# A change to a kernel

A Trainium2 kernel in raw Bass. Each change is traced through the code before it is run; then its result is given, and at the end why.

## The inputs

From the reference program:

~~~python
kernel_name = 'mk_adaln_attn_ffn_d1_seqx_r8_f5a783'
~~~

The reference program's inputs, by name, type and shape:

~~~text
x: float32 [32, 32, 512]
itok_Bx16_0_63: int32 [32, 16]
itok_B_207_1644: int32 [32]
itok_B_14_62: int32 [32]
L0_cond_Wq: float32 [4096, 512]
L0_cond_Wk: float32 [1024, 512]
L0_cond_Wv: float32 [1024, 512]
L0_cond_Wo: float32 [512, 4096]
L0_cond_q_norm_w: float32 [128]
L0_cond_k_norm_w: float32 [128]
L0_cond_k_cache: float32 [64, 32, 8, 128]
L0_cond_v_cache: float32 [64, 32, 8, 128]
L0_attn_Lambda_ri: float32 [64, 2]
L0_attn_p_ri: float32 [64, 2]
L0_attn_q_ri: float32 [64, 2]
L0_attn_Vc_ri: float32 [64, 64, 2]
L0_attn_Ct_ri: float32 [1, 64, 2]
L0_attn_Bp: float32 [64, 1]
L0_attn_D: float32 [1]
L0_attn_log_step: float32 [1]
L0_cond2_W: float32 [512, 512]
L0_cond2_b: float32 [512]
L0_cond2_lora_A: float32 [64, 512, 16]
L0_cond2_lora_B: float32 [64, 512, 16]
L0_ffn_W: float32 [512, 512]
L0_ffn_b: float32 [512]
L0_ffn_Wq: float32 [256, 512]
L0_ffn_Wk: float32 [256, 512]
L0_ffn_A: float32 [8, 16, 512]
L0_ffn_Bm: float32 [8, 512, 16]
~~~

## The kernel

This version passes the check below. Parts that the changes do not touch are left out, as marked.

~~~python
from contextlib import ExitStack
import numpy as np
import concourse.bass as bass
from concourse import mybir
F32 = mybir.dt.float32
F32R = mybir.dt.float32r
I32 = mybir.dt.int32
ALU = mybir.AluOpType
ACT = mybir.ActivationFunctionType
AX = mybir.AxisListType
ds = bass.ds
P = 128
BATCH, SEQ, HID = 32, 32, 512
D, HQ, HK = 128, 32, 8
PAGES, PSIZE, NPP = 64, 32, 16
LC = NPP * PSIZE
LK = LC + SEQ
PRING = 4
HALVES = 2
HB = BATCH // HALVES
HT = HB * SEQ
TILES = HT // P
KC = HID // P
GU = 4
UNITS = HK // GU
NS = GU - 1
NSB = UNITS * NS
SLOTS = 4
NSTATE = 64
RANK, NLORA = 16, 64
EXPERTS, DK = 8, 32
GRP = P // RANK
NGRP = HB // GRP
BLOCKS = 24
PROJ = 12 * TILES
KU = 2 * TILES
NQK = 10 * TILES
LAG = 6
STEPS = HB * HK
QUADS = STEPS // GU
BIG = 2.0 ** 100
MAGIC = 12582912.0
TWO_PI = 2.0 * np.pi
# ... lines 44 to 46 left out
PI_LO = 3.14159250
EPS = 1e-6
SCALE = 1.0 / float(np.sqrt(D))
LORA_SCALING = 2.0
IN_RANGE = "the block table names pages of the cache"
SPLIT = 9
CONST_PARTS = [("ident", P), ("iota", LC), ("invf", D // 2), ("seqpos", 1), ("lmask", GRP * SEQ),
               ("opr", 4), ("opi", 4), ("omr", 4), ("omi", 4)]
CONST_AT = {}
# ... lines 56 to 59 left out
NCONST = _at
def w_count(n):
    return 16 * (BLOCKS // SLOTS - (n % SLOTS == 0))
def w_landed(n):
    return 16 * (n // SLOTS + (n % SLOTS != 0))
# ... lines 65 to 67 left out
    def put(name, a):
        c[:, CONST_AT[name][0]:CONST_AT[name][1]] = a
# ... lines 70 to 84 left out
def build(nc, xT_d, w_d, amat_d, bmT_d, kpages_d, vpages_d, lA_d, lB_d, rows_d, vcT_d, bp_d, dls_d,
          norm_d, bias_d, table_d, lens_d, lens_td, ids_d, const_d, dft_d, out_d):
    kn_d = nc.dram_tensor("k_new", (BATCH, UNITS, D, GU * SEQ), F32, kind="Internal").ap()
    vn_d = nc.dram_tensor("v_new", (BATCH, GU * SEQ, UNITS * D), F32, kind="Internal").ap()
    kp_t = nc.dram_tensor("conv_kernel", (2 * HID,), F32, kind="Internal")
    kp_d = kp_t.ap()
    with ExitStack() as ctx:
        def sb(name, shape, dt=F32):
            return ctx.enter_context(nc.sbuf_tensor(name, shape, dt))
        def sem(name):
            return ctx.enter_context(nc.semaphore(name))
        PS = ctx.enter_context(nc.psum_tensor("PS", [P, 8 * 512], F32))
        def bank(n):
            return PS[:, 512 * n:512 * (n + 1)]
        KSZ, VSZ = (NPP + 1) * HK * PSIZE, 4 * HK * D + UNITS * D
        KVSZ = 18944
        with nc.sbuf_tensor("qo_parts", [P, HB * HQ * SEQ], F32R) as qo_parts, \
                nc.sbuf_tensor("ring_parts", [P, SLOTS * KC * 512], F32R) as ring_parts, \
                nc.sbuf_tensor("kv_parts", [P, KVSZ], F32R) as kv_parts:
# ... lines 104 to 135 left out
        def con(name):
            a, b = CONST_AT[name]
            return consts[:, a:b]
        ident = con("ident")
        oT = qo[:, :].rearrange("p (b n t) -> p b n t", b=HB, n=HQ)
        oT_lo = qo_parts[:, :].rearrange("p (b n t) -> p b n t", b=HB, n=HQ)
        def slot_lo(n):
            return ring_parts[:, n * 2048:(n + 1) * 2048].rearrange("p (c n) -> p c n", c=KC)
        def slot(n):
            return ring[:, n * 2048:(n + 1) * 2048].rearrange("p (c n) -> p c n", c=KC)
        def prob(n):
            at = 2 * 2048 + (n - 1) * LK
            return prob0[:, :] if n == 0 else ring[:, at:at + LK]
        prob_new = ring[:, 2 * 2048 + 3 * LK:2 * 2048 + 3 * LK + UNITS * P].rearrange("p (u x) -> p u x", u=UNITS)
        def kbuf(u):
            return kv[:, u * KSZ:(u + 1) * KSZ].rearrange("p (j g t) -> p j g t", g=HK, t=PSIZE)
        def kbuf_lo(u):
            return kv_parts[:, u * KSZ:(u + 1) * KSZ].rearrange("p (j g t) -> p j g t", g=HK, t=PSIZE)
        def vbuf(u):
            at = 2 * KSZ + u * VSZ
            return kv[:, at:at + 4 * HK * D].rearrange("p (c n) -> p c n", c=4)
        def vnew(u):
            at = 2 * KSZ + u * VSZ + 4 * HK * D
            return kv[:, at:at + UNITS * D]
# ... lines 160 to 171 left out
        def v_stage(col, m):
            return stage[:, m % 2, :] if col else first_stage[:, m, :]
# ... lines 174 to 180 left out
        def part(at, n):
            return qo[:, at:at + n]
        uT = [mask[:, 0, 0:LC], mask[:, 1, 0:LC], probT[:, 0, :], probT[:, 1, :]]
        x1T = part(2048, 2048).rearrange("p (c n) -> p c n", c=KC)
# ... lines 185 to 188 left out
        cond_hi = kv_parts[:, 9216:11264].rearrange("p (c n) -> p c n", c=KC)
        x1_hi = kv_parts[:, 11264:13312].rearrange("p (c n) -> p c n", c=KC)
        x1_lo = [k_hi[:, 0, 0:512], k_hi[:, 1, 0:512],
                 q_hi[:, :, :].rearrange("p u x -> p (u x)")[:, 0:512],
                 q_lo[:, :, :].rearrange("p u x -> p (u x)")[:, 0:512]]
# ... lines 194 to 202 left out
        def scratch(n):
            free[0] += n
            return kv[:, free[0] - n:free[0]]
# ... lines 206 to 221 left out
        S = scratch(32).rearrange("p (r v c) -> p r v c", r=2, v=4)
# ... lines 223 to 226 left out
        NANG = TILES * D // 2
# ... lines 228 to 237 left out
        w_in = [sem(f"w_in{n}") for n in range(SLOTS)]
# ... lines 239 to 259 left out
        chi_ready = sem("chi_ready")
        clo_ready = sem("clo_ready")
        x1hi_ready = sem("x1hi_ready")
        x1lo_ready = sem("x1lo_ready")
# ... lines 264 to 335 left out
        sp_past, pool_past, dve_past = sem("sp_past"), sem("pool_past"), sem("dve_past")
# ... lines 337 to 339 left out
        NMISC = 3 + 2 + 4
        @block.sync
        def _(sp):
# ... lines 343 to 345 left out
            def load_w(h, n, i=0):
                if n < 4:
                    sp.wait_ge(w_free, h * (BLOCKS // 2) + n + 1)
                elif n < 16:
                    sp.wait_ge(proj_ready, h * PROJ + i * (4 * TILES) + (n - 3) * TILES)
                else:
                    sp.wait_ge(w_free, h * (BLOCKS // 2) + n - 11)
                if n == 20:
                    sp.wait_ge(kp_out, 16)
                    src = bass.AP(kp_t, 1, [[1, P], [P, KC], [1, HID]])
                    sp.dma_start(slot(n % SLOTS), src).then_inc(w_in[n % SLOTS], 16)
                    return
                m = n if n < 20 else n - 1
                src = w_d[ds(i * SLOTS + m, 1), :, :].rearrange("a p n -> (a p) n")
                sp.dma_start(ring[:, (n % SLOTS) * 2048:(n % SLOTS + 1) * 2048], src)\
                    .then_inc(w_in[n % SLOTS], 16)
            def load_first(h):
                if h:
                    sp.wait_ge(w_free, h * (BLOCKS // 2) + 1)
                for c in range(KC):
                    rows = slice(c * P, (c + 1) * P)
                    sp.dma_start(xA[:, c, :], xT_d[rows, h * HT:(h + 1) * HT]).then_inc(x_in[c], 16)
                    sp.dma_start(slot(0)[:, c, :], w_d[0, :, c * 512:(c + 1) * 512]).then_inc(w_first_in[c], 16)
                    if not h and c == 1:
                        for r in range(4):
# ... lines 371 to 382 left out
            with sp.Fori(0, HALVES) as h:
# ... lines 384 to 390 left out
                def page_registers(b):
                    _, pages = nc.values_load_multi_w_load_instructions(
                        table[0:1, ds(b * NPP, NPP)], engines=(mybir.EngineType.SP,),
                        min_val=0, max_val=PAGES - 1, skip_runtime_bounds_check_because=IN_RANGE)
                    return pages
                def load_key_pages(par, pages, first, last):
                    for j in range(first, last):
                        sp.dma_start(kbuf(par)[:, j, :, :].rearrange("p g t -> p (g t)"),
                                     kpages_d[ds(pages[j], 1), :, :].rearrange("a p n -> (a p) n"))\
                            .then_inc(k_in[par], 16)
                def load_new_keys(b, par):
                    sp.dma_start(kbuf(par)[:, NPP, :, :].rearrange("p (u g) t -> p u (g t)", u=UNITS),
                                 kn_d[ds(h * HB + b, 1), :, :, :].rearrange("a u p n -> p (a u) n"))\
                        .then_inc(k_in[par], 16)
                def load_new_values(b, par, landed):
                    sp.dma_start(vnew(par),
                                 vn_d[ds(h * HB + b, 1), :, :].rearrange("o (t a) n -> (o a) t n", a=GU))\
                        .then_inc(landed, 16)
                value_order = [4 * c + a for c in range(4) for a in (0, 2, 1, 3)]
                def load_value_page(par, j, page):
                    sp.dma_start(vbuf(par)[32 * (j % 4):32 * (j % 4) + 32, j // 4, :],
                                 vpages_d[ds(page, 1), :, :].rearrange("a p n -> (a p) n"))\
                        .then_inc(v_in[par], 16)
                def load_kv(b, par):
                    pages = page_registers(b)
                    sp.wait_ge(k_free, h * HB + b - 1)
                    load_key_pages(par, pages, 0, NPP)
                    sp.wait_ge(v_free, h * (HB - 1) + b - 1)
                    for j in value_order:
                        load_value_page(par, j, pages[j])
# ... lines 421 to 457 left out
                                      bass.AP(rows_d.tensor, 0, [[0, P], [1, 6 * NSTATE]])),
                                     (svec[:, 7, :], bass.AP(rows_d.tensor, 6 * NSTATE, [[0, P], [1, NSTATE]])),
                                     (svec[:, 9, :], bass.AP(rows_d.tensor, 7 * NSTATE, [[0, P], [1, NSTATE]]))]:
                        sp.dma_start(dst, src).then_inc(space_in, 16)
                load_w(h, 15)
                sp.wait_ge(new_turned, QUADS * (h + 1))
                sp.sem_inc(sp_past, 1)
                load_w(h, 14)
                sp.wait_ge(o_done, QUADS * (h + 1))
                sp.sem_inc(sp_past, 1)
                with sp.If(h < 1):
                    sp.dma_start(dft.rearrange("p r c n -> p (r c n)"), dft_d).then_inc(dft_in, 16)
                sp.dma_start(xD, xT_d[:, ds(h * HT, HT)].rearrange("(c p) t -> p c t", p=P))\
                    .then_inc(last_in, 16)
                sp.dma_start(amat.rearrange("p c n -> p (c n)"), amat_d).then_inc(last_in, 16)
                sp.dma_start(bmT, bmT_d).then_inc(last_in, 16)
                for b in range(HB):
                    which = sp.value_load(ids[0:1, ds(h * HB + b, 1)], min_val=0, max_val=NLORA - 1)
                    sp.dma_start(lA[:, b, :, :].rearrange("p c r -> p (c r)"),
                                 lA_d[ds(which, 1), :, :].rearrange("a p n -> (a p) n"))\
                        .then_inc(lora_in, 16)
                    sp.dma_start(lB[(b % GRP) * RANK:(b % GRP + 1) * RANK, b // GRP, :],
                                 lB_d[ds(which, 1), :, :].rearrange("a r n -> (a r) n"))\
                        .then_inc(lora_in, 16)
                for n in range(16, BLOCKS):
                    if n == 20:
                        with sp.If(h < 1):
                            sp.wait_ge(krow_ready, 3)
                            sp.dma_start(kp_d.rearrange("(a n) -> a n", a=1), krow).then_inc(kp_out, 16)
                    load_w(h, n)
                with sp.If(h < 1):
                    sp.dma_start(table[:, :], table_d[:, HB * NPP:]).then_inc(table_in, 16)
                    load_first(1)
                    for n in range(1, 3):
                        load_w(1, n)
                for o in range(KC):
                    sp.wait_ge(out_ready, KC * (h + 1) + o + 1)
                    sp.dma_start(out_d[o * P:(o + 1) * P, ds(h * HT, HT)], outT[:, o, :]).then_inc(out_done, 16)
                with sp.If(h < 1):
                    load_w(1, 3)
                sp.wait_ge(out_done, 16 * KC * (h + 1))
                sp.sem_inc(half_free, 1)
            sp.wait_ge(out_done, 16 * KC * HALVES)
        @block.gpsimd
        def _(pool):
            def lower_of(h, n, c, i=0):
                pool.wait_ge(bhi_ready, h * PROJ + i * (4 * KC) + n * KC + c + 1)
                pool.sem_inc(pool_past, 1)
                nc.gpsimd.tensor_tensor(slot_lo(n % SLOTS)[:, c, :], slot(n % SLOTS)[:, c, :],
                                        block_hi[:, (n % 2) * KC + c, :], ALU.subtract)\
                    .then_inc(blo_ready, 1)
            for c in range(KC):
                lower_of(0, 0, c)
            with pool.Fori(0, HALVES) as h:
                def lower(n, c, i=0):
                    lower_of(h, n, c, i)
                for c in range(KC):
                    lower(1, c)
                for n in range(KU):
                    lower(2 + n // TILES, n % TILES)
                with pool.Fori(0, 2) as i:
                    for n in range(4 * TILES):
                        lower(4 + n // TILES, n % TILES, i)
                def scale_probs(b, g, early=False):
                    u, a = g // GU, g % GU
                    pool.wait_ge(rinv_ready, h * STEPS + b * HK + g + 1)
                    if a == 0 and not early:
                        pool.wait_ge(new_turned, h * QUADS + b * UNITS + u - 1)
                    pool.sem_inc(pool_past, 1)
                    main, new = prob(g % PRING)[:, 0:LC], prob(g % PRING)[:, LC:LK]
                    nc.gpsimd.tensor_scalar(prob_new[:, u, a * SEQ:(a + 1) * SEQ], new, rinv[:, g:g + 1], 1.0,
                                            ALU.mult, ALU.mult).then_inc(new_scaled, 1)
                    nc.gpsimd.tensor_scalar(main, main, rinv[:, g:g + 1], 1.0, ALU.mult, ALU.mult)\
                        .then_inc(p_ready, 1)
                def lower_key(b, par, g):
                    e = g // GU * NS + g % GU
                    pool.wait_ge(khi_ready, (h * HB + b) * NSB + e + 1)
                    pool.sem_inc(pool_past, 1)
                    nc.gpsimd.tensor_tensor(
                        kbuf_lo(par)[:, :, g, :], kbuf(par)[:, :, g, :],
                        k_hi[:, e % 2, :].rearrange("p (j t) -> p j t", t=PSIZE), ALU.subtract)\
                        .then_inc(klo_ready, 1)
                def lower_keys(b, par, first, last=False):
                    if first:
                        lower_key(b, par, 0)
                    for g in range(HK):
                        if g % GU == NS and g < HK - 1:
                            lower_key(b, par, g + 1)
                        elif g == HK - 1 and not last:
                            lower_key(b + 1, 1 - par, 0)
                        elif 0 < g % GU < NS:
                            lower_key(b, par, g)
                        if g >= 2:
                            scale_probs(b, g - 2, first)
                        elif not first:
                            scale_probs(b - 1, g - 2 + HK)
                lower_keys(0, 0, True)
                with pool.Fori(0, HB // 2 - 1) as bb:
                    lower_keys(bb * 2 + 1, 1, False)
                    lower_keys(bb * 2 + 2, 0, False)
                lower_keys(HB - 1, 1, False, True)
                for g in range(HK - 2, HK):
                    scale_probs(HB - 1, g)
                for head in range(HQ):
                    n, a = head // 4, head % 4
                    pool.wait_ge(whi_ready, h * HQ + head + 1)
                    pool.sem_inc(pool_past, 1)
                    nc.gpsimd.tensor_tensor(slot_lo(n % SLOTS)[:, a, :], slot(n % SLOTS)[:, a, :],
                                            whi[:, a, :], ALU.subtract).then_inc(wlo_ready, 1)
                for c in range(KC):
                    pool.wait_ge(chi_ready, h * KC + c + 1)
                    pool.sem_inc(pool_past, 1)
                    nc.gpsimd.tensor_tensor(slot_lo(1)[:, c, :], slot(1)[:, c, :], cond_hi[:, c, :], ALU.subtract)\
                        .then_inc(clo_ready, 1)
                for n in range(2 * KC):
                    pool.wait_ge(lhi_ready, h * (2 * KC) + n + 1)
                    pool.sem_inc(pool_past, 1)
                    nc.gpsimd.tensor_tensor(slot_lo(2 + n // KC)[:, n % KC, :], slot(2 + n // KC)[:, n % KC, :],
                                            last_hi[:, n // KC, n % KC, :], ALU.subtract)\
                        .then_inc(llo_ready, 1)
                with pool.If(h < 1):
                    for c in range(KC):
                        lower_of(1, 0, c)
        @block.scalar
        def _(act):
            for dst, src in [(consts[:, :], const_d),
                             (lens_bi[:, :], bass.AP(lens_d.tensor, 0, [[0, P], [1, BATCH]])),
                             (normw[:, :, :].rearrange("p a n -> p (a n)"),
                              bass.AP(norm_d.tensor, 0, [[0, P], [1, 2 * D]]))]:
                act.dma_start(dst, src).then_inc(misc_in, 16)
            act.wait_ge(warm_ready, 1)
            nc.scalar.activation(warm[:, 1:2], warm[:, 0:1], ACT.Copy).then_inc(warmed, 1)
            def upper_first(h):
                for c in range(KC):
                    act.wait_ge(x_in[c], 16 * (h + 1))
                    nc.scalar.activation(x_hi[:, c, :], xA[:, c, :], ACT.Copy).then_inc(xhi_ready, 1)
                    act.wait_ge(w_first_in[c], 16 * (h + 1))
                    nc.scalar.activation(block_hi[:, c, :], slot(0)[:, c, :], ACT.Copy).then_inc(bhi_ready, 1)
            upper_first(0)
            with act.Fori(0, HALVES) as h:
                def upper(n, c, i=0):
                    if c == 0:
                        act.wait_ge(w_in[n % SLOTS], h * w_count(n) + i * 16 + w_landed(n))
                        if n >= 2:
                            act.wait_ge(proj_ready, h * PROJ + i * (4 * TILES) + (n - 1) * TILES)
                    nc.scalar.activation(block_hi[:, (n % 2) * KC + c, :], slot(n % SLOTS)[:, c, :], ACT.Copy)\
                        .then_inc(bhi_ready, 1)
                def keep_v(col, m):
                    unit = m if col == 0 else TILES + NQK + m
                    act.wait_ge(proj_ready, h * PROJ + unit + 1)
                    if col == 0:
                        pass
                    elif m < 2:
                        act.wait_ge(kn_out[m % 2], 8 * KU * (h + 1))
                    else:
                        act.wait_ge(vn_out[m % 2], h * (8 * KU) + 48)
                    nc.scalar.activation(v_stage(col, m), bank(m if col == 1 and m < 2 else 4 + m), ACT.Copy)\
                        .then_inc(v_read, 1)
                def send_v(m):
                    act.wait_ge(v_read, h * (2 * TILES) + TILES + m + 1)
                    act.dma_start(vn_d[ds(h * HB + 4 * m, 4), :, D:2 * D]
                                  .rearrange("b (t a) d -> (b t) a d", a=GU),
                                  v_stage(1, m).rearrange("p (a d) -> p a d", a=GU))\
                        .then_inc(vn_out[m % 2], 16)
# ... lines 622 to 637 left out
                def root(n, dst, src):
                    act.wait_ge(var_ready, 3 * h + n + 1)
                    nc.scalar.activation(dst, src, ACT.Sqrt).then_inc(root_ready, 1)
                def store_k(n):
# ... lines 642 to 644 left out
                    nc.scalar.activation(
                        stage[:, n % 2, :].rearrange("p (b a t) -> p b a t", b=4, a=4),
                        bank(4 + n % 2).rearrange("p (a b t) -> p b a t", a=4, b=4),
                        ACT.Copy).then_inc(turn_read, 1)
                    act.wait_ge(turn_read, h * NQK + n + 1)
                    act.dma_start(kn_d[ds(h * HB + (n % TILES) * 4, 4), n // TILES, :, :]
# ... lines 651 to 653 left out
                def keep_q(n, i=0):
                    q = n - KU
                    act.wait_ge(turned, h * NQK + i * (4 * TILES) + n + 1)
                    m, blk = q % TILES, q // TILES
                    dst = qo[:, m * 4096:(m + 1) * 4096].rearrange("p (b g x) -> p b g x", b=4, g=HK)
                    dst = dst[:, :, i * 4 + blk, :].rearrange("p b (a t) -> p b a t", a=4)
                    nc.scalar.activation(dst, bank(4 + n % 2).rearrange("p (a b t) -> p b a t", a=4, b=4),
                                         ACT.Copy).then_inc(turn_read, 1)
                for c in range(KC):
                    upper(1, c)
# ... lines 664 to 699 left out
                def upper_q(u, at):
                    nc.scalar.activation(q_hi[:, u, :], qo[:, ds(at, NS * D)], ACT.Copy).then_inc(qhi_ready, 1)
                    nc.scalar.activation(q_now[:, u, :], qo[:, ds(at + NS * D, D)], ACT.Copy).then_inc(q_copied, 1)
                def upper_keys(b, par, g):
                    if g == 0:
                        act.wait_ge(k_in[par], h * (136 * HB) + (b - par) * 136 + 272)
                    e = g // GU * NS + g % GU
                    nc.scalar.activation(k_hi[:, e % 2, :].rearrange("p (j t) -> p j t", t=PSIZE),
                                         kbuf(par)[:, :, g, :], ACT.Copy).then_inc(khi_ready, 1)
                def mask_of(b, par):
                    nc.scalar.activation(rq[:, par, :], rowscale[:, ds(b * HK, HK)], ACT.Copy).then_inc(mask_ready, 1)
                    nc.scalar.activation(mask[:, par, 0:LC], con("iota"), ACT.Relu,
                                         bias=lens_b[:, ds(h * HB + b, 1)]).then_inc(mask_ready, 1)
                def spread_new(b, u):
                    act.wait_ge(new_turned, h * QUADS + b * UNITS + u + 1)
                    if isinstance(b, int) and b == 0 and u == 0:
                        act.wait_ge(spread_clear, h + 1)
                    else:
                        act.wait_ge(o_done, h * QUADS + b * UNITS + u)
                    act.sem_inc(act_past, 1)
                    for a in range(GU):
                        rows = slice(a * SEQ, (a + 1) * SEQ)
                        nc.scalar.activation(spread[rows, a * P:(a + 1) * P], PS[rows, 2560:2688], ACT.Copy)\
                            .then_inc(spread_ready, 1)
                def keep_o(b, u):
                    act.wait_ge(o_done, h * QUADS + b * UNITS + u + 1)
                    act.sem_inc(act_past, 1)
                    nc.scalar.activation(qo[:, ds(b * (HQ * SEQ) + u * GU * D, GU * D)], bank(6 + u), ACT.Copy)\
                        .then_inc(ot_read, 1)
                def load_new_keys(b, par):
                    act.wait_ge(k_free, h * HB + b - 1)
                    act.sem_inc(act_past, 1)
                    act.dma_start(kbuf(par)[:, NPP, :, :].rearrange("p (u g) t -> p u (g t)", u=UNITS),
                                  kn_d[ds(h * HB + b, 1), :, :, :].rearrange("a u p n -> p (a u) n"))\
                        .then_inc(k_in[par], 16)
                def load_new_values(b, par):
                    act.wait_ge(v_free, h * (HB - 1) + b - 1)
                    act.sem_inc(act_past, 1)
                    act.dma_start(vnew(par),
                                  vn_d[ds(h * HB + b, 1), :, :].rearrange("o (t a) n -> (o a) t n", a=GU))\
                        .then_inc(v_in[par], 16)
                def step(b, par, g, first, last=False):
# ... lines 742 to 758 left out
                    if g % GU == 0 and g < HK:
                        nb, u = (b, 1) if g == 0 else ((b + 1) % HB, 0)
                        upper_q(u, nb * (HQ * SEQ) + u * GU * D)
                    if g % GU == 2 and not (first and g < GU):
                        spread_new(b if g > GU else b - 1, int(g < GU))
# ... lines 764 to 801 left out
                def upper_w(head):
                    n, a = head // 4, head % 4
                    if a == 0:
                        act.wait_ge(w_in[n % SLOTS], h * w_count(n) + w_landed(12 + n))
                    if head >= 4:
                        act.wait_ge(parts_used, h * HQ + head - 2)
                    nc.scalar.activation(whi[:, a, :], slot(n % SLOTS)[:, a, :], ACT.Copy)\
                        .then_inc(whi_ready, 1)
                def upper_o(head):
                    if head == 0:
                        act.wait_ge(ot_read, QUADS * (h + 1) - 1)
                    if head == HQ // 2:
                        act.wait_ge(ot_read, QUADS * (h + 1))
                    nc.scalar.activation(ohi[:, head % 4, :].rearrange("p (b t) -> p b t", b=HB),
                                         oT[:, :, head, :], ACT.Copy).then_inc(ohi_ready, 1)
                upper_w(0)
                upper_w(1)
                keep_o(HB - 1, 0)
                upper_o(0)
                spread_new(HB - 1, 1)
                upper_o(1)
                keep_o(HB - 1, 1)
                for head in range(HQ):
                    if head >= 2:
                        upper_w(head)
                        upper_o(head)
                    if head == 7:
                        with act.If(h < 1):
                            act.wait_ge(bvec_ready, 1)
                            for v in range(2):
                                nc.scalar.activation(svec[:, 6 + 2 * v, :], bank(7)[:, v * NSTATE:(v + 1) * NSTATE],
                                                     ACT.Copy).then_inc(bvec_copied, 1)
                for c in (3, 2):
                    act.wait_ge(u_ready, 4 * h + KC - c)
                    nc.scalar.activation(uT[c], bank(c), ACT.Copy).then_inc(u_act, 1)
                act.wait_ge(u_ready, 4 * h + 4)
                act.wait_ge(w_in[1], h * 96 + 96)
                for c in range(KC):
                    nc.scalar.activation(cond_hi[:, c, :], slot(1)[:, c, :], ACT.Copy).then_inc(chi_ready, 1)
                def upper_last(b, c):
                    act.wait_ge(w_in[2 + b], h * 96 + 96)
                    nc.scalar.activation(last_hi[:, b, c, :], slot(2 + b)[:, c, :], ACT.Copy).then_inc(lhi_ready, 1)
                for t in range(KC):
                    act.wait_ge(x1_ready, 4 * h + t + 1)
                    nc.scalar.activation(x1_hi[:, t, :], x1T[:, t, :], ACT.Copy).then_inc(x1hi_ready, 1)
                for n in range(2 * KC):
                    upper_last(n // KC, n % KC)
                for c in range(KC):
                    act.wait_ge(z_ready, 4 * h + c + 1)
                    nc.scalar.activation(zT[:, c, :], bank(1 + c), ACT.Identity, bias=bias[:, c:c + 1])\
                        .then_inc(z_read, 1)
                    act.wait_ge(z_read, 4 * h + c + 1)
                    nc.scalar.activation(z_hi[:, c, :], zT[:, c, :], ACT.Copy).then_inc(zhi_ready, 1)
                with act.If(h < 1):
                    upper_first(1)
                for m in range(TILES):
                    act.wait_ge(qk_ready, 4 * h + m + 1)
                    nc.scalar.activation(qf[:, m, :], PS[:, 2560 + (m % 2) * 512:2816 + (m % 2) * 512],
                                         ACT.Copy).then_inc(q_read, 1)
                act.wait_ge(shifted, h + 1)
                nc.scalar.activation(small[:, 2, :], small[:, 1, :], ACT.Exp, scale=1.0 / float(np.sqrt(DK)))\
                    .then_inc(exped, 1)
                act.wait_ge(wht_ready, h + 1)
                nc.scalar.activation(whT, bank(4), ACT.Copy).then_inc(wht_read, 1)
        @block.tensor
        def _(pe):
            def transform():
                pe.wait_ge(roots_ready, 1)
                pe.wait_ge(dft_in, 16)
                for c in range(4):
                    for r in range(2):
                        mm = nc.tensor.matmul(PS[0:1, 3584:4096], S[:, r, 0, c:c + 1], dft[:, r, c, :],
                                              start=(c == 0 and r == 0), stop=(c == 3 and r == 1))
                mm.then_inc(kern_ready, 1)
            with pe.Fori(0, HALVES) as h:
                def turn(n, i=0):
                    at = h * NQK + i * (4 * TILES) + n
                    pe.wait_ge(rot_ready, at + 1)
                    if n >= 2:
                        pe.wait_ge(turn_read, at - 1)
                    for a in range(4):
                        mm = nc.tensor.transpose(bank(4 + n % 2)[:, a * P:(a + 1) * P],
                                                 rot[:, n % 8, a * D:(a + 1) * D], ident)
                    mm.then_inc(turned, 1)
                def tile(n, m, dst, i=0):
                    hi = block_hi[:, (n % 2) * KC:(n % 2 + 1) * KC, :]
                    lo = slot_lo(n % SLOTS)
                    at = h * PROJ + i * (4 * TILES) + n * TILES
                    ms = slice(m * P, (m + 1) * P)
# ... lines 891 to 915 left out
                for c in range(KC):
# ... lines 917 to 926 left out
                    for m in range(TILES):
                        mm = nc.tensor.matmul(bank(4 + m), x_hi[:, c, m * P:(m + 1) * P], slot_lo(0)[:, c, :],
                                              start=False, stop=(c == KC - 1))
                        if c == KC - 1:
# ... lines 931 to 995 left out
                def turn_new(b, u, first):
                    pe.wait_ge(new_scaled, h * STEPS + b * HK + (u + 1) * GU)
                    if not (first and u == 0):
                        pe.wait_ge(spread_ready, GU * (h * QUADS + b * UNITS + u))
                    nc.tensor.transpose(PS[:, 2560:2688], prob_new[:, u, :], ident).then_inc(new_turned, 1)
# ... lines 1001 to 1020 left out
                def values_new(b, par, u):
                    if isinstance(b, int) and b == 0 and u == 0:
                        pe.wait_ge(spread_clear, h + 1)
                        pe.wait_ge(first_vnew_in, 16 * (h + 1))
                    pe.wait_ge(spread_ready, GU * (h * QUADS + b * UNITS + u + 1))
                    nc.tensor.matmul(bank(6 + u), vnew(par)[:, u * D:(u + 1) * D], spread, start=False, stop=True)\
                        .then_inc(o_done, 1)
# ... lines 1028 to 1061 left out
                for head in range(HQ):
                    n, a = head // 4, head % 4
                    w, o = slot_lo(n % SLOTS)[:, a, :], oT_lo[:, :, head, :]
                    pe.wait_ge(whi_ready, h * HQ + head + 1)
                    pe.wait_ge(ohi_ready, h * HQ + head + 1)
                    order = range(KC) if head < HQ - 1 else range(KC - 1, -1, -1)
                    for k, c in enumerate(order):
# ... lines 1069 to 1071 left out
                        if k == 0:
                            mm.then_inc(parts_used, 1)
                            pe.wait_ge(wlo_ready, h * HQ + head + 1)
                        nc.tensor.matmul(bank(c), w[:, cs], ohi[:, a, :], start=False, stop=False)
                        if k == 0:
                            pe.wait_ge(olo_ready, h * HQ + head + 1)
                        mm = nc.tensor.matmul(bank(c), whi[:, a, cs], o, start=False,
                                              stop=(head == HQ - 1))
# ... lines 1080 to 1088 left out
                    if head == 23:
                        with pe.If(h < 1):
                            transform()
                pe.wait_ge(w_in[0], (h + 1) * w_count(0))
                for t in range(KC):
                    for c in range(KC - 1, KC - 2 - t, -1):
# ... lines 1095 to 1108 left out
                def cond(o):
                    os = slice(o * P, (o + 1) * P)
                    for c in range(KC):
                        pe.wait_ge(x1hi_ready, 4 * h + c + 1)
                        nc.tensor.matmul(bank(1 + o), cond_hi[:, c, os], x1_hi[:, c, :], start=(c == 0), stop=False)
                        nc.tensor.matmul(bank(1 + o), slot_lo(1)[:, c, os], x1_hi[:, c, :], start=False, stop=False)
                        pe.wait_ge(x1lo_ready, 4 * h + c + 1)
                        nc.tensor.matmul(bank(1 + o), cond_hi[:, c, os], x1_lo[c], start=False, stop=False)
                def cond_lora(o):
                    for r in range(NGRP):
                        mm = nc.tensor.matmul(PS[:, 512 * (1 + o) + 256 * r:512 * (1 + o) + 256 * (r + 1)],
                                              lB[:, r, o * P:(o + 1) * P], inter[:, 256 * r:256 * (r + 1)],
                                              start=False, stop=(r == NGRP - 1))
                    mm.then_inc(z_ready, 1)
                pe.wait_ge(clo_ready, KC * (h + 1))
                pe.wait_ge(u_dve, 2 * h + 2)
                cond(0)
# ... lines 1126 to 1143 left out
                def last(o, c):
                    os = slice(o * P, (o + 1) * P)
                    nc.tensor.matmul(bank(o), last_hi[:, 1, c, os], z_hi[:, c, :], start=(c == 0), stop=False)
                    nc.tensor.matmul(bank(o), last_hi[:, 1, c, os], z_lo[:, c, :], start=False, stop=False)
                    return nc.tensor.matmul(bank(o), slot_lo(3)[:, c, os], z_hi[:, c, :], start=False, stop=False)
# ... lines 1149 to 1175 left out
                def combine(o):
                    nc.tensor.matmul(bank(o), bmT[:, o * P:(o + 1) * P], whT, start=False, stop=True)\
                        .then_inc(o_ready, 1)
# ... lines 1179 to 1198 left out
        def _(dve):
            V = nc.vector
            count = [0]
            def link(ins):
                count[0] += 1
                ins.then_inc(own, 1)
                dve.wait_ge(own, count[0])
            def positions():
                dve.wait_ge(misc_in, 16 * NMISC)
                link(V.tensor_copy(pos[:, :], lens_i[:, :]))
                link(V.tensor_copy(lens_b[:, :], lens_bi[:, :]))
                link(V.tensor_scalar(lens_b[:, :], lens_b[:, :], -BIG, BIG, ALU.mult, ALU.add))
                link(V.memset(mask[:, :, LC:LK], 0.0))
                link(V.tensor_scalar(pos[:, :], pos[:, :], con("seqpos"), None, ALU.add))
            def angles(h):
# ... lines 1214 to 1221 left out
                dve.wait_ge(ang_step, base + 2)
                V.tensor_scalar(angn, angn, MAGIC, None, ALU.subtract).then_inc(ang_step, 1)
                for k, part_ in enumerate((C1, C2, C3)):
                    dve.wait_ge(ang_step, base + 3 + k)
# ... lines 1226 to 1238 left out
            def steps():
                link(V.tensor_scalar(bpB, ident[0:NSTATE, :], 0.0, bp, ALU.mult, ALU.add))
                dve.sem_inc(bpb_ready, 1)
                dve.wait_ge(gain_ready, 1)
                link(V.tensor_scalar(gain[:, 1:2], gain[:, 0:1], 2.0, None, ALU.mult))
                link(V.tensor_scalar(gm[:, 0, :], con("omr"), gain[:, 1:2], None, ALU.mult))
                link(V.tensor_scalar(gm[:, 1, :], con("omi"), gain[:, 1:2], None, ALU.mult))
            def row(v):
                return svec[:, v, :].unsqueeze(1).to_broadcast([P, 4, NSTATE])
            def col(a):
                return a.unsqueeze(2).to_broadcast([P, 4, NSTATE])
            def denominators_re():
                link(V.tensor_tensor(dpart[:, 0], row(0), col(con("opr")), ALU.mult))
                link(V.tensor_tensor(dt2, row(1), col(con("opi")), ALU.mult))
                link(V.tensor_tensor(dpart[:, 0], dpart[:, 0], dt2, ALU.subtract))
                link(V.tensor_tensor(dd[:, 0], col(gm[:, 0, :]), dpart[:, 0], ALU.subtract))
            def denominators_im():
                link(V.tensor_tensor(dpart[:, 1], row(0), col(con("opi")), ALU.mult))
                link(V.tensor_tensor(dt2, row(1), col(con("opr")), ALU.mult))
                link(V.tensor_tensor(dpart[:, 1], dpart[:, 1], dt2, ALU.add))
                link(V.tensor_tensor(dd[:, 1], col(gm[:, 1, :]), dpart[:, 1], ALU.subtract))
            def moduli():
                link(V.tensor_tensor(den, dd[:, 0], dd[:, 0], ALU.mult))
                link(V.tensor_tensor(dt2, dd[:, 1], dd[:, 1], ALU.mult))
                link(V.tensor_tensor(den, den, dt2, ALU.add))
            def inverses():
                link(V.reciprocal(den, den))
            def inverse_parts():
                link(V.tensor_tensor(inv[:, 0], dd[:, 0], den, ALU.mult))
                link(V.scalar_tensor_tensor(inv[:, 1], dd[:, 1], -1.0, den, ALU.mult, ALU.mult))
            def xs(v):
                return svec[:, v:v + 2, :].unsqueeze(2).to_broadcast([P, 2, 2, NSTATE])
            def ys(v):
                return svec[:, v:v + 2, :].unsqueeze(1).to_broadcast([P, 2, 2, NSTATE])
            t4 = tmp4.rearrange("p (a b n) -> p a b n", a=2, b=2)
            def numerators_re():
                dve.wait_ge(bvec_copied, 2)
                link(V.tensor_tensor(v4[:, 0], xs(2), ys(6), ALU.mult))
                link(V.tensor_tensor(t4, xs(4), ys(8), ALU.mult))
                link(V.tensor_tensor(v4[:, 0], v4[:, 0], t4, ALU.add))
            def numerators_im():
                link(V.tensor_tensor(v4[:, 1], xs(2), ys(8), ALU.mult))
                link(V.tensor_tensor(t4, xs(4), ys(6), ALU.mult))
                link(V.tensor_tensor(v4[:, 1], v4[:, 1], t4, ALU.subtract))
            def vb(r):
                return vv[:, r].unsqueeze(2).to_broadcast([P, 4, 4, NSTATE])
            def ib(r):
                return inv[:, r].unsqueeze(1).to_broadcast([P, 4, 4, NSTATE])
            def products(a):
                link(V.tensor_tensor(big1, vb(0), ib(a), ALU.mult))
            def cross_products(b):
                link(V.tensor_tensor(big2, vb(1), ib(b), ALU.mult))
            def combined(op):
                link(V.tensor_tensor(big1, big1, big2, op))
            def summed(r):
                link(V.tensor_reduce(S[:, r], big1, AX.X, ALU.add))
            def cmul(o, a, b):
                link(V.tensor_tensor(cx[:, o], a[0], b[0], ALU.mult))
                link(V.tensor_tensor(cx[:, 22], a[1], b[1], ALU.mult))
                link(V.tensor_tensor(cx[:, o], cx[:, o], cx[:, 22], ALU.subtract))
                link(V.tensor_tensor(cx[:, o + 1], a[0], b[1], ALU.mult))
                link(V.tensor_tensor(cx[:, 22], a[1], b[0], ALU.mult))
                link(V.tensor_tensor(cx[:, o + 1], cx[:, o + 1], cx[:, 22], ALU.add))
            def c2(o):
                return (cx[:, o], cx[:, o + 1])
            def sv(v):
                return (S[:, 0, v], S[:, 1, v])
            one_plus = (con("opr"), con("opi"))
            def inverse_sum():
                cmul(0, one_plus, sv(3))
                link(V.tensor_scalar(cx[:, 0], cx[:, 0], 1.0, None, ALU.add))
            def inverse():
                link(V.tensor_tensor(cx[:, 2], cx[:, 0], cx[:, 0], ALU.mult))
                link(V.tensor_tensor(cx[:, 3], cx[:, 1], cx[:, 1], ALU.mult))
                link(V.tensor_tensor(cx[:, 2], cx[:, 2], cx[:, 3], ALU.add))
                link(V.reciprocal(cx[:, 3], cx[:, 2]))
                link(V.tensor_tensor(cx[:, 4], cx[:, 0], cx[:, 3], ALU.mult))
                link(V.scalar_tensor_tensor(cx[:, 5], cx[:, 1], -1.0, cx[:, 3], ALU.mult, ALU.mult))
            def at_roots():
                cmul(10, c2(8), c2(6))
                link(V.tensor_tensor(S[:, 0, 0], S[:, 0, 0], cx[:, 10], ALU.subtract))
                link(V.tensor_tensor(S[:, 1, 0], S[:, 1, 0], cx[:, 11], ALU.subtract))
            def lower_x(h, parts=range(KC)):
                for c in parts:
                    dve.wait_ge(xhi_ready, h * KC + c + 1)
                    V.tensor_tensor(x_lo[:, c, :], xA[:, c, :], x_hi[:, c, :], ALU.subtract)\
                        .then_inc(xlo_ready, 1)
# ... lines 1326 to 1329 left out
            with dve.Fori(0, HALVES) as h:
                angles(h)
                dve.wait_ge(trig_ready, 2 * h + 2)
                def wn(kind, lo):
                    return normw[:, kind, lo:lo + H2].unsqueeze(1).to_broadcast([P, TILES, H2])
# ... lines 1335 to 1378 left out
                def norm_keys(blk):
                    dve.wait_ge(sq_done, NQK * h + TILES * (blk + 1))
                    V.tensor_scalar(rstd[:, 0, :], ss[:, blk, :], 1.0 / D, EPS, ALU.mult, ALU.add)\
                        .then_inc(var_ready, 1)
                    inverse_roots(blk, *(rstd[:, v, :] for v in range(4)))
                    dve.wait_ge(k_added, KU * h + TILES * (blk + 1))
                    for m in range(TILES):
                        r3 = rot[:, (4 * blk + m) % 8, :].rearrange("p (a x) -> p a x", a=4)
                        V.tensor_tensor(r3, r3, rstd[:, 3, 4 * m:4 * m + 4].unsqueeze(2)
                                        .to_broadcast([P, 4, D]), ALU.mult).then_inc(rot_ready, 1)
                def lower_q(u, at):
                    V.tensor_tensor(q_lo[:, u, :], qo[:, at], q_hi[:, u, :], ALU.subtract).then_inc(qlo_ready, 1)
                def norm_rows():
                    dve.wait_ge(sq_done, NQK * (h + 1))
# ... lines 1393 to 1413 left out
                def step(b, par, g, first):
# ... lines 1415 to 1436 left out
                    if g < HK and g % GU == 1:
                        nb, u = (b, 1) if g == 1 else ((b + 1) % HB, 0)
                        dve.wait_ge(qhi_ready, h * (QUADS + 1) + b * UNITS + g // GU + 2)
                        dve.sem_inc(dve_past, 1)
                        lower_q(u, ds(nb * (HQ * SEQ) + u * GU * D, NS * D))
                for g in range(HK):
                    step(0, 0, g, True)
# ... lines 1444 to 1456 left out
                def lower(head):
                    o, hi = oT[:, :, head, :], ohi[:, head % 4, :].rearrange("p (b t) -> p b t", b=HB)
                    dve.wait_ge(ohi_ready, h * HQ + head + 1)
                    V.tensor_tensor(oT_lo[:, :, head, :], o, hi, ALU.subtract).then_inc(olo_ready, 1)
                with dve.If(h < 1):
                    for head in range(HQ):
                        lower(head)
                        if head == 1:
# ... lines 1465 to 1484 left out
                        elif head == 12:
                            combined(ALU.subtract)
                        elif head == 13:
                            summed(0)
# ... lines 1489 to 1504 left out
                        elif head == 22:
                            at_roots()
                            dve.sem_inc(roots_ready, 1)
                        elif head == 29:
                            dve.wait_ge(kern_ready, 1)
                            V.memset(krow[:, 0:HID], 0.0).then_inc(krow_ready, 1)
                            V.tensor_copy(krow[:, HID:2 * HID], PS[0:1, 3584:4096]).then_inc(krow_ready, 1)
                            dve.wait_ge(krow_ready, 2)
                            V.tensor_scalar(krow[:, HID:HID + 1], krow[:, HID:HID + 1], dls[0:1, 0:1], None, ALU.add)\
                                .then_inc(krow_ready, 1)
                with dve.If(h > 0):
                    for head in range(HQ):
                        lower(head)
                for c in (1, 0):
                    dve.wait_ge(u_ready, 4 * h + KC - c)
                    V.tensor_copy(uT[c], bank(c)).then_inc(u_dve, 1)
                dve.wait_ge(lora_in, 16 * 2 * HB * (h + 1))
                dve.wait_ge(last_in, 48 * (h + 1))
                for g in range(NGRP):
                    V.tensor_copy(lA_packed[:, g, :, :].rearrange("p c (b r) -> p b c r", b=GRP),
                                  lA[:, g * GRP:(g + 1) * GRP, :, :]).then_inc(lora_packed, 1)
                for t in range(KC):
                    dve.wait_ge(y_ready, 4 * h + t + 1)
                    V.tensor_tensor(x1T[:, t, :], bank(4 + t), xD[:, t, :], ALU.add).then_inc(x1_ready, 1)
                    dve.wait_ge(x1hi_ready, 4 * h + t + 1)
                    V.tensor_tensor(x1_lo[t], x1T[:, t, :], x1_hi[:, t, :], ALU.subtract).then_inc(x1lo_ready, 1)
                dve.wait_ge(inter_ready, h + 1)
                V.tensor_tensor(inter.rearrange("p (r n) -> p r n", r=NGRP),
                                bank(0).rearrange("p (r n) -> p r n", r=NGRP),
                                con("lmask").unsqueeze(1).to_broadcast([P, NGRP, GRP * SEQ]), ALU.mult)\
                    .then_inc(interm, 1)
                for c in range(KC):
                    dve.wait_ge(zhi_ready, 4 * h + c + 1)
                    V.tensor_tensor(z_lo[:, c, :], zT[:, c, :], z_hi[:, c, :], ALU.subtract).then_inc(zlo_ready, 1)
                with dve.If(h < 1):
                    lower_x(1)
                for m in range(TILES):
                    dve.wait_ge(q_read, 4 * h + m + 1)
                    V.tensor_tensor(prod[:, m, :], PS[:, 2816 + (m % 2) * 512:3072 + (m % 2) * 512],
                                    qf[:, m, :], ALU.mult).then_inc(prod_ready, 1)
                dve.wait_ge(prod_ready, 4 * h + 4)
                base = h * 5
                me = small[:, 0, :].rearrange("p (m e) -> p m e", m=TILES)
                def bc(a):
                    return a.unsqueeze(2).to_broadcast([P, TILES, EXPERTS])
                V.tensor_reduce(small[:, 0, :], prod.rearrange("p m (e k) -> p (m e) k", k=DK), AX.X, ALU.add)\
                    .then_inc(gate, 1)
                dve.wait_ge(gate, base + 1)
                V.tensor_reduce(small[:, 4, 0:TILES], me, AX.X, ALU.max).then_inc(gate, 1)
                dve.wait_ge(gate, base + 2)
                V.tensor_tensor(small[:, 1, :].rearrange("p (m e) -> p m e", m=TILES), me,
                                bc(small[:, 4, 0:TILES]), ALU.subtract).then_inc(shifted, 1)
                dve.wait_ge(exped, h + 1)
                ex = small[:, 2, :].rearrange("p (m e) -> p m e", m=TILES)
# ... lines 1559 to 1570 left out
                for o in range(KC):
                    dve.wait_ge(o_ready, 4 * h + o + 1)
                    V.scalar_tensor_tensor(outT[:, o, :], bank(o), bias[:, KC + o:KC + o + 1], x1T[:, o, :],
                                           ALU.add, ALU.add).then_inc(out_ready, 1)
def kernel(**inputs):
# ... lines 1576 to 1578 left out
    def chunked(w):
        return w.T.reshape(-1, P, w.shape[0]).transpose(1, 0, 2)
    def blocks(w):
        return np.stack([chunked(w[n:n + 512]).reshape(P, -1) for n in range(0, w.shape[0], 512)])
# ... lines 1583 to 1616 left out
    for name, v in arrays.items():
        v = np.ascontiguousarray(v)
        feed[f"in_{name}"] = v
        args.append(nc.dram_tensor(f"in_{name}", v.shape, mybir.dt.from_np(v.dtype),
                                   kind="ExternalInput").ap())
    out = nc.dram_tensor("out", (HID, BATCH * SEQ), F32, kind="ExternalOutput").ap()
# ... lines 1623 to 1626 left out
~~~

## The check

Each version is built for the chip and then run in the instruction-level simulator with its race detector on. The run must end, and the outputs must be finite and agree with the reference within bounds. A version can fail by a data race, a semaphore race, a deadlock, NaN or inf, wrong values, a read of memory that it has not written, or a refusal by the build. The simulator fills memory that was never written with NaN and refuses most reads of bytes that still belong to an earlier tile.

## Change 1, to the kernel above

~~~diff
--- before.py
+++ after.py
@@ -564,11 +564,12 @@
                     pool.sem_inc(pool_past, 1)
                     nc.gpsimd.tensor_tensor(slot_lo(n % SLOTS)[:, a, :], slot(n % SLOTS)[:, a, :],
                                             whi[:, a, :], ALU.subtract).then_inc(wlo_ready, 1)
-                for c in range(KC):
-                    pool.wait_ge(chi_ready, h * KC + c + 1)
-                    pool.sem_inc(pool_past, 1)
-                    nc.gpsimd.tensor_tensor(slot_lo(1)[:, c, :], slot(1)[:, c, :], cond_hi[:, c, :], ALU.subtract)\
-                        .then_inc(clo_ready, 1)
+                    if head >= HQ - KC:
+                        c = head - (HQ - KC)
+                        pool.wait_ge(chi_ready, h * KC + c + 1)
+                        pool.sem_inc(pool_past, 1)
+                        nc.gpsimd.tensor_tensor(slot_lo(1)[:, c, :], slot(1)[:, c, :], cond_hi[:, c, :],
+                                                ALU.subtract).then_inc(clo_ready, 1)
                 for n in range(2 * KC):
                     pool.wait_ge(lhi_ready, h * (2 * KC) + n + 1)
                     pool.sem_inc(pool_past, 1)
@@ -825,6 +826,11 @@
                     if head >= 2:
                         upper_w(head)
                         upper_o(head)
+                    if head == HQ - KC:
+                        act.wait_ge(w_in[1], h * 96 + 96)
+                    if head >= HQ - KC:
+                        c = head - (HQ - KC)
+                        nc.scalar.activation(cond_hi[:, c, :], slot(1)[:, c, :], ACT.Copy).then_inc(chi_ready, 1)
                     if head == 7:
                         with act.If(h < 1):
                             act.wait_ge(bvec_ready, 1)
@@ -835,9 +841,6 @@
                     act.wait_ge(u_ready, 4 * h + KC - c)
                     nc.scalar.activation(uT[c], bank(c), ACT.Copy).then_inc(u_act, 1)
                 act.wait_ge(u_ready, 4 * h + 4)
-                act.wait_ge(w_in[1], h * 96 + 96)
-                for c in range(KC):
-                    nc.scalar.activation(cond_hi[:, c, :], slot(1)[:, c, :], ACT.Copy).then_inc(chi_ready, 1)
                 def upper_last(b, c):
                     act.wait_ge(w_in[2 + b], h * 96 + 96)
                     nc.scalar.activation(last_hi[:, b, c, :], slot(2 + b)[:, c, :], ACT.Copy).then_inc(lhi_ready, 1)
@@ -1526,8 +1529,9 @@
                 for t in range(KC):
                     dve.wait_ge(y_ready, 4 * h + t + 1)
                     V.tensor_tensor(x1T[:, t, :], bank(4 + t), xD[:, t, :], ALU.add).then_inc(x1_ready, 1)
-                    dve.wait_ge(x1hi_ready, 4 * h + t + 1)
-                    V.tensor_tensor(x1_lo[t], x1T[:, t, :], x1_hi[:, t, :], ALU.subtract).then_inc(x1lo_ready, 1)
+                    for c in ((), (0,), (1,), (2, 3))[t]:
+                        dve.wait_ge(x1hi_ready, 4 * h + c + 1)
+                        V.tensor_tensor(x1_lo[c], x1T[:, c, :], x1_hi[:, c, :], ALU.subtract).then_inc(x1lo_ready, 1)
                 dve.wait_ge(inter_ready, h + 1)
                 V.tensor_tensor(inter.rearrange("p (r n) -> p r n", r=NGRP),
                                 bank(0).rearrange("p (r n) -> p r n", r=NGRP),
~~~

### Trace

1. The diff, hunk by hunk.
   - Hunk 1 (Pool): the four `slot_lo(1)` subtracts of `cond_hi` move into the head loop, after the `wlo_ready` subtract of heads 28 to 31. They wait on `chi_ready`, increment `clo_ready`, and touch `slot(1)`, `slot_lo(1)` and `cond_hi` (kv_parts 9216:11264).
   - Hunk 2 (Activation): a wait on `w_in[1]` at `h * 96 + 96` is added at head 28. One `cond_hi` copy with a `chi_ready` increment is added at each of heads 28 to 31.
   - Hunk 3 (Activation): the same wait and four copies are removed from behind the `u_ready` wait.
   - Hunk 4 (Vector): the `x1_lo` subtracts trail by one. Trip t=0 does none, t=1 does c=0, t=2 does c=1, and t=3 does c=2 and c=3.

2. Counts for hunk 1. `HQ - KC` is 32 - 4 = 28, so heads 28, 29, 30, 31 give c = 0, 1, 2, 3. The waits are `chi_ready` >= 1, 2, 3, 4 in half 0 and 5 to 8 in half 1. Activation increments four times a half in the same c order, and `clo_ready` still gains 4 a half for `pe.wait_ge(clo_ready, KC * (h + 1))`. The thresholds agree.

3. Does head 28's Pool work overwrite the ring slot that the heads still need? Heads 28 to 31 have n = 7, slot 3. `slot_lo(1)` is slot 1, last used by n = 5, heads 20 to 23. The load of block 21 into slot 1 waits on `w_free` at `h * 12 + 10`. The printed thresholds for blocks 16 to 23 run from 5 to 12, one per head block, which makes 10 the release of head block 5. The increments of `w_free` are among the omitted lines. The slot choice itself is consistent.

4. Which load does the new Activation wait need? `w_in[1]` is incremented by 16 for each block n with n % 4 == 1: blocks 1, 5, 9, 13, 17, 21. That is six loads, 96 in a half. At h=0 the value 80 is reached by block 17, and 96 requires block 21. The next load on that slot, `load_w(1, 1)`, is issued after block 21, so it cannot supply the sixth increment.

5. When does the sync queue issue block 21 in half 0? The loop is `for n in range(16, BLOCKS)`, in order. Blocks 16 to 19 need `w_free` 5 to 8. At n = 20, under `sp.If(h < 1)`, it runs `sp.wait_ge(krow_ready, 3)`, then stores `krow` with `kp_out`. `load_w(h, 20)` then waits `kp_out` 16. Only afterwards does n = 21 come. So at h=0 block 21 is issued after `krow_ready` has reached 3.

6. Who raises `krow_ready`? The Vector engine does, in the `h < 1` head loop, at `elif head == 29`: the memset, the copy of PS[0:1, 3584:4096], and the add of `dls`, one increment each. No other printed line increments it. Before that branch, the same trip calls `lower(head)`, whose first instruction is `dve.wait_ge(ohi_ready, h * HQ + head + 1)`. For head 29 and h=0 that is `ohi_ready` >= 30.

7. Who raises `ohi_ready` to 30? `upper_o(head)` on Activation does, once per head. Heads 0 and 1 are done before the loop, and head k inside it for k >= 2. After `upper_o(28)` the count is 29. `upper_o(29)` is in trip 29, after everything in trip 28.

8. Does the new wait stand between the two? In trip 28 the order is `upper_w(28)`, `upper_o(28)`, then `act.wait_ge(w_in[1], 96)`, then the copy of c=0. Trip 29 comes behind it on the same engine queue, which the Trainium skill's PSUM page gives as strict FIFO. The circle at h=0 is therefore:
   - Activation at head 28 waits for block 21.
   - Block 21 sits behind the sync queue's `krow_ready` >= 3.
   - `krow_ready` sits behind Vector's `lower(29)`, which needs `ohi_ready` 30.
   - `ohi_ready` 30 sits behind Activation's head 28 wait.

   No other printed increment opens it.

9. Could the kernel row be produced earlier by another path? `kern_ready` comes from `transform()` on the tensor engine after head 23, and that does arrive. The row writes are nevertheless placed only in the head 29 branch, after `lower(29)`. In the earlier text the `w_in[1]` wait stood after all 32 heads, so `ohi_ready` reached 32 first and the row could be written; the move removes exactly that order. In half 1 the sync `If` is skipped and `kp_out` already holds 16, so the circle exists only in half 0, which is met first.

10. Hunk 2's operands. `cond_hi` is an F32R SBUF view, written by an Activation Copy from `slot(1)`, the same instruction as before, so it is legal. Writing it earlier raises the question of whether kv_parts 9216:11264 overlaps Vector scratch cut from `kv` and still live at heads 28 to 31. The `scratch` calls and the relation of `kv` to `kv_parts` are partly left out, so this stays undecided. It is also not reached, because the copy stands behind the blocked wait.

11. Hunk 3's removed wait. The `u_ready` >= 4 wait remains ahead of the `x1_hi` writes, so only the `cond_hi` copies lost it. The `upper_last` waits on slots 2 and 3 are unchanged.

12. Hunk 4. In trip t=1 the wait is `x1hi_ready` >= 1 for c=0, after `x1_ready` has reached 2. In t=3 the waits are 3 and 4, after `x1_ready` is 4. Activation's copy t waits only on `x1_ready` t+1, so no circle appears there. Each c is covered once and in order, so `x1lo_ready` c+1 still marks `x1_lo[c]`. `x1T[:, c, :]` was written in an earlier or the same trip, and the `x1hi_ready` wait implies that write completed. This hunk closes.

13. Weighing. The `x1_lo` delay and the Pool counts hold. The possible overlap of `cond_hi` with scratch cannot be decided and lies behind the blocked instruction. The circle of steps 5 to 8 holds on every schedule in the first half, with Activation, sync and Vector each stuck, and Pool and the tensor engine then starving. The forecast is a deadlock in half 0 at head 28.

Verdict before the run: it deadlocks (chance of passing: 2 in 100).

### Result

The version deadlocked.

~~~text
DeadlockException: Deadlock detected!
simulate(): machine quiescent with 10 timeline(s) still parked — deadlock:
  Core 0: ACT waits for SP, SP waits for DVE, DVE waits for ACT.
  The program has branches, so an instruction said to be still to come may never run.
  Core 0: ACT is stuck at I-3643 (Activation, kernel.py:833): w_in1 (Sem113) is 80 and must be >= 96. SP I-157 (DMACopy, kernel.py:360) adds 16 on each pass of its loop, and SP is stuck in that loop at I-1345; 4 more instructions would add to it.
  Core 0: SP is stuck at I-1345 (DMACopy, kernel.py:486): krow_ready (Sem149) is 0 and must be >= 3. DVE I-7591 (Memset, kernel.py:1513) would add 1, but comes 1 instruction after I-7589, where DVE is stuck; 2 more instructions would add to it.
  Core 0: DVE is stuck at I-7589 (TensorTensor, kernel.py:1463): ohi_ready (Sem188) is 29 and must be >= 30. ACT I-3476 (Activation, kernel.py:816) adds 1 on each pass of its loop, and ACT is stuck in that loop at I-3643; 31 more instructions would add to it.
  Core 0: PE is stuck at I-6030 (EventSemaphore, just before kernel.py:1073): whi_ready (Sem187) is 29 and must be >= 30. ACT I-34
~~~

## Trying a fix

Steps 5 to 8 found this circle. ACT holds `w_in1` at 80 of 96, SP `krow_ready` at 0 of 3, DVE `ohi_ready` at 29 of 30. With the sync and Vector queues left as they are, the added `w_in[1]` wait in trip 28 must stand behind `upper_o(29)`; trip 29 is the earliest place that keeps the copies inside the head loop.

~~~diff
--- before.py
+++ after.py
@@ -827,9 +827,10 @@
                         upper_w(head)
                         upper_o(head)
-                    if head == HQ - KC:
+                    if head == HQ - 3:
                         act.wait_ge(w_in[1], h * 96 + 96)
-                    if head >= HQ - KC:
-                        c = head - (HQ - KC)
-                        nc.scalar.activation(cond_hi[:, c, :], slot(1)[:, c, :], ACT.Copy).then_inc(chi_ready, 1)
+                    if head >= HQ - 3:
+                        for c in ((0, 1), (2,), (3,))[head - (HQ - 3)]:
+                            nc.scalar.activation(cond_hi[:, c, :], slot(1)[:, c, :], ACT.Copy)\
+                                .then_inc(chi_ready, 1)
                     if head == 7:
                         with act.If(h < 1):
~~~

`ohi_ready` reaches 30 before Activation waits, so the kernel row, block 20 and block 21 can follow. Pool's wait at head 28 stands behind `wlo_ready` 29, and Activation needs only `parts_used` 27, 28 and 29 for heads 29 to 31, so no new circle appears. `chi_ready` still gains four a half. The main risk is that `cond_hi` overlaps something in left-out lines that the last heads still read and that the `u_ready` wait used to protect. Chance of passing: 77 in 100.

The patched version passed the check.

The pass confirms that the circle is gone once the wait stands behind `upper_o(29)`. It met no race on `cond_hi`, though no run tested the Vector hunk alone, and the patched version was not run on a chip. The patch cures the fault. It gives up the first copy's place in trip 28, and the copies for c = 0 and 1 now share trip 29. The sync queue's place for block 21 may be another place to mend.

## Why change 1 failed

The rule comes from the code: each queue's wait stands before the increment that the next one needs. The skill's PSUM page states strict FIFO for the Activation and Vector queues, so a chip should hang too (inferred, not run). The earlier kernel was protected by the place of the `w_in[1]` wait, after all 32 heads.

The trace in hindsight. The forecast was right, and steps 5 to 8 decided it. Recounted: 28 + 4 = 32 heads, six loads of 16 make 96, and two heads before the loop plus trips 2 to 28 make 29.

Step 3 leaned on `w_free` increments left out of the print, and step 10 left the `cond_hi` overlap with scratch undecided. The failing run does not reach that copy. The patched version still makes the `cond_hi` copies inside the head loop, now in trips 29 to 31, so its pass shows that the checker met no race there. It does not test a copy in trip 28, and it settles nothing about a chip.

To carry over. When a wait for a loaded block moves earlier on one queue, walk the loading queue's program order up to that block, and check that no wait there needs an increment that the moved wait now holds back, directly or through another queue.
